# A change to a kernel

A Trainium2 kernel in raw Bass. Each change is traced through the code before it is run; then its result is given, and at the end why.

## The inputs

From the reference program:

~~~python
kernel_name = 'mk_xattn_ffn_d1_seqx_r8_371e19'
~~~

The reference program's inputs, by name, type and shape:

~~~text
x: float32 [32, 64, 128]
ctx_1024: float32 [32, 64, 128]
L0_xattn_Wq: float32 [128, 128]
L0_xattn_bq: float32 [128]
L0_xattn_Wk: float32 [128, 128]
L0_xattn_bk: float32 [128]
L0_xattn_Wv: float32 [128, 128]
L0_xattn_bv: float32 [128]
L0_ffn_gate_w: float32 [128, 8]
L0_ffn_gate_b: float32 [8]
L0_ffn_w1: float32 [8, 128, 1024]
L0_ffn_b1: float32 [8, 1024]
L0_ffn_w2: float32 [8, 512, 128]
L0_ffn_b2: float32 [8, 128]
~~~

## The kernel

This version passes the check below. Parts that the changes do not touch are left out, as marked.

~~~python
from contextlib import ExitStack
import numpy as np
import concourse.bass as bass
from concourse import mybir
F32 = mybir.dt.float32
F32R = mybir.dt.float32r
BF16 = mybir.dt.bfloat16
I32 = mybir.dt.int32
ALU = mybir.AluOpType
ACT = mybir.ActivationFunctionType
AX = mybir.AxisListType.X
P = 128
BATCH, SEQ, D = 32, 64, 128
TOK = BATCH * SEQ
NT = TOK // P
G = NT // 2
SLOTS = SEQ // 2
E = 8
FF = 512
FC = FF // P
CH = 2
XT = 256
MAX_TILES = (CH * TOK - E) // XT + E
HALVES = XT // P
AHEAD = 3
NCOL = HALVES * (MAX_TILES + AHEAD)
HOT_STARTS = (0, NT // 4, NT // 2, NT - NT // 4, NT - NT // 8)
HOT_PARTS = tuple(zip(HOT_STARTS, HOT_STARTS[1:] + (NT,)))
QUAD = D // 4
TURNS = (range(0, 4), range(4, 8), range(8, 12), range(12, 14), range(14, NT))
NEG = -3.0e38
LN_EPS = 1e-5
BACK = ((0, 3), (3, 8), (8, 13), (13, NT))
LOGISTIC_R, LOGISTIC_N = 3.9, 10
NYQ_SCALE = float(np.exp(3j * 1.5 * np.arctan(np.log(SLOTS + 1e-10))).real) / SEQ
BF16_ONE = 0x3F80
_W = [("ident", 128), ("fwd", 2 * 128), ("alt", 2 * 2), ("wave", 1), ("dc", 3 * 128),
# ... lines 38 to 43 left out
NCONST = _at
NFIRST = COL["inv"][0]
FROM_RE = {(0, 0, 0): (0, 1), (0, 0, 1): (2, 1), (1, 0, 0): (2, -1), (1, 0, 1): (0, 1),
           (0, 1, 0): (1, 1), (0, 1, 1): (3, 1), (1, 1, 0): (3, 1), (1, 1, 1): (1, -1)}
FROM_IM = {(0, 0, 0): (1, -1), (0, 0, 1): (3, -1), (1, 0, 0): (3, -1), (1, 0, 1): (1, 1),
           (0, 1, 0): (0, 1), (0, 1, 1): (2, 1), (1, 1, 0): (2, -1), (1, 1, 1): (0, 1)}
def constants():
# ... lines 51 to 55 left out
    def put(name, v):
        c[:, COL[name][0]:COL[name][1]] = np.asarray(v, np.float64).reshape(P, -1)
# ... lines 58 to 82 left out
    put("wave", np.tile(1.0 + 0.1 * wave, 2))
# ... lines 84 to 86 left out
    put("iota", np.tile(np.arange(P), (P, 1)))
    put("pcol", np.arange(P)[:, None] + P * np.arange(CH)[None, :])
    put("rev", np.tile(E - np.arange(E), (P, 1)))
    put("steps", np.tile(XT * np.arange(E), (P, 1)))
# ... lines 91 to 104 left out
class Steps:
    def __init__(self, eng, sem):
        self.eng, self.sem, self.n, self.base = eng, sem, 0, 0
    def done(self, ins):
        ins.then_inc(self.sem, 1)
        self.n += 1
    def settle(self):
        self.eng.wait_ge(self.sem, self.base + self.n)
    def enter(self, at, per_body):
        self.start, self.per_body = self.n, per_body
        self.base, self.n = self.start + at * per_body, 0
    def leave(self, times):
        assert self.n == self.per_body, (self.n, self.per_body)
        self.base, self.n = 0, self.start + times * self.per_body
def build(nc, x, ctx_in, wq, bq, wk, bk, wv, bv, gate_w, gate_b, w1, b1, w2, b2, cst, nyq, out, mem_scale):
    xn_dram = nc.dram_tensor("xn_rows", [TOK, D], F32, kind="Internal").ap()
    y_rows = CH * TOK + P * NCOL
    y_dram = nc.dram_tensor("y_rows", [y_rows, D], F32, kind="Internal").ap()
    tiles = lambda ap: ap.rearrange("(t p) d -> p t d", p=P)
    x_t, ctx_t, out_t, xn_t = tiles(x), tiles(ctx_in), tiles(out), tiles(xn_dram)
    with ExitStack() as ctx:
        def sb(name, shape, dt=F32):
            return ctx.enter_context(nc.sbuf_tensor(name, shape, dt))
        def sem(name):
            return ctx.enter_context(nc.semaphore(name))
        const = sb("const", [P, NCONST])
        shared_a = sb("shared_a", [P, NT * P])
        nyq_inv = shared_a[:, 0:NT * P // 2]
        xq = sb("xq", [P, CH, NT, D])
        x_sb, q_sb = xq[:, 0], xq[:, 1]
        ctx_sb = sb("ctx_sb", [P, NT, D])
        x1_sb = sb("x1_sb", [P, NT, D])
# ... lines 137 to 142 left out
        warm = sb("warm", [P, 2 * D], BF16)
# ... lines 144 to 147 left out
        gb_sb = sb("gb_sb", [P, 1, E])
        w1_hi = sb("w1_hi", [P, E, 2 * FF], F32R)
        w1_lo = sb("w1_lo", [P, E, 2 * FF], F32R)
        w1_spare = sb("w1_spare", [P, 2, 2 * FF])
        w2_sb = sb("w2_sb", [P, E * FC, D])
        pair_in = lambda ap: ap.rearrange("p (e t) d -> p e (t d)", e=2)
        w1_pair = [pair_in(x1_sb[:]), w1_spare[:], pair_in(x_sb), pair_in(q_sb)]
        b1_rows = sb("b1_rows", [E * 2 * FC, P])
        b2_sb = sb("b2_sb", [P, E, D])
        b1_col = sb("b1_col", [P, E * 2 * FC])
        stats = sb("stats", [P, NT, 6])
        tok = sb("tok", [P, 16, NT])
        spec = sb("spec", [P, 2, 2, 2, P])
        spec_n = sb("spec_n", [P, 2, BATCH])
        q_basis = sb("q_basis", [P, 2, 256])
# ... lines 163 to 191 left out
        slot = sb("slot", [P, CH * NT])
        slot_i = sb("slot_i", [P, 3, CH * NT], I32)
        slot_f = sb("slot_f", [P, 2, CH * NT], BF16)
        iota_b = sb("iota_b", [P, P], BF16)
        hot_lo = shared_a[:].bitcast(BF16).rearrange("p (n q) -> p n q", q=P)
        hot_hi = basis[:].rearrange("p s m d -> p (s m d)")[:, 0:CH * NT * NCOL // 2].bitcast(BF16).rearrange(
            "p (n c) -> p n c", c=NCOL)
        hot_val = shared_b[:].bitcast(BF16).rearrange("p (n a c) -> p n a c", a=2, c=NCOL)
        by_choice = lambda ap: ap.rearrange("p (j t) a c -> p j t a c", j=CH)
        row = sb("row", [P, 6, NCOL])
        lists_all = sb("lists_all", [P, MAX_TILES + 2 * AHEAD, 2, HALVES], I32)
        taken, taken_a = sb("taken", [1, 2]), sb("taken_a", [1, 1])
        lists_now = sb("lists_now", [P, 2, 2, HALVES], I32)
        xg, y_sb = spec[:, 0], spec[:, 1]
        xT_hi = sb("xT_hi", [P, XT], F32R)
        xT_lo = sb("xT_lo", [P, XT], F32R)
        act, silu = prod1, prod2
        x_now = sb("x_now", [P, HALVES, D])
        y_in = xq[:].rearrange("p j t d -> p (j t) d").rearrange("p (t j) d -> p t j d", j=CH)
        x1T = res = ctx_sb
        x1T_bank = lambda t: t // 4 if t < NT - 2 else 0
        bank = ctx.enter_context(nc.psum_tensor("bank", [P, 8, 512], F32))
        def C(name, rows=P):
            return const[0:rows, COL[name][0]:COL[name][1]]
        def mat_steps(half, m2):
            h = half[:].rearrange("p (i q) (r c d) -> p i q r c d", i=2, r=2, d=QUAD)
            m = m2[:].rearrange("p i r (c d) -> p i (r c) d", d=QUAD)
            return ((m[:, 0, 0:2], h[:, 0, 0, 0], h[:, 0, 1, 1], ALU.subtract),
                    (m[:, 0, 2:4], h[:, 0, 0, 1, ::-1], h[:, 0, 1, 0, ::-1], ALU.add),
                    (m[:, 1, 2:4], h[:, 1, 0, 1], h[:, 1, 1, 0], ALU.add),
                    (m[:, 1, 0], h[:, 1, 0, 0, 1], h[:, 1, 1, 1, 1], ALU.subtract),
                    (m[:, 1, 1], h[:, 1, 1, 1, 0], h[:, 1, 0, 0, 0], ALU.subtract))
        def sum_steps(m2, s):
            n0, n1 = (m2[:, i].rearrange("p r (c d) -> p (r c) d", d=QUAD) for i in range(2))
            at = s.rearrange("p (n d) -> p n d", d=QUAD)
            pairs = lambda n: n.rearrange("p (r c) d -> p r c d", r=2)
            add = s[:, 0:6 * QUAD].rearrange("p (r c d) -> p r c d", r=2, d=QUAD)[:, :, 0:3:2]
            return ((add, pairs(n0), pairs(n1), ALU.add),
                    (at[:, 6:9:2], n1[:, 0:2], n0[:, 0:2], ALU.subtract),
                    (at[:, 1:8:6][:, ::-1], n0[:, 2:4], n1[:, 2:4], ALU.subtract))
        const_in, rest_in, ctx_in_s, w_in, small_in = (sem(n) for n in ("const_in", "rest_in", "ctx_in", "w_in", "small_in"))
        x_in = [sem(f"x_in{c}") for c in range(2)]
        bias_in, b1_in, w1_hi_ready, w1_ready = (sem(n) for n in ("bias_in", "b1_in", "w1_hi_ready", "w1_ready"))
        w1_in = [sem(f"w1_in{i}") for i in range(4)]
        ident_ready, bias_split, warm_ready, w1_first_hi = (sem(n) for n in ("ident_ready", "bias_split", "warm_ready", "w1_first_hi"))
        w2_in, nyq_in, padded, nyq_split, casts_ready = (sem(n) for n in ("w2_in", "nyq_in", "padded", "nyq_split", "casts_ready"))
        w_turned, basis_ready, parts_ready, bias_ready, b1_turned, b1_ready = (
            sem(n) for n in ("w_turned", "basis_ready", "parts_ready", "bias_ready", "b1_turned", "b1_ready"))
        v_step, p_step, a_step = sem("v_step"), sem("p_step"), sem("a_step")
        var_ready, sd_ready, norm_ready, exp_ready, scale_ready = (
            sem(n) for n in ("var_ready", "sd_ready", "norm_ready", "exp_ready", "scale_ready"))
        q_ready, nyq_dft, nyq_spec, nyq_proj, nyq_q, nyq_sums = (
            sem(n) for n in ("q_ready", "nyq_dft", "nyq_spec", "nyq_proj", "nyq_q", "nyq_sums"))
        q_basis_ready, last_sums = sem("q_basis_ready"), sem("last_sums")
        dft_done, spec_ready, qk_done, v_done, prod1_ready, half1_ready, prod2_ready, half2_ready, sums_ready, att_done, x1_ready = (
            sem(n) for n in ("dft_done", "spec_ready", "qk_done", "v_done", "prod1_ready", "half1_ready", "prod2_ready",
                             "half2_ready", "sums_ready", "att_done", "x1_ready"))
        var2_ready, sd2_ready, scale2_ready, xn_ready, xn_out, x1_turned, x1T_ready, gate_done = (
            sem(n) for n in ("var2_ready", "sd2_ready", "scale2_ready", "xn_ready", "xn_out", "x1_turned",
                             "x1T_ready", "gate_done"))
        gap_ready, gap_exp, rowsum_ready, counted, bounds_ready, hot_hi_ready, hot_p_ready, hot_c_ready, hots_ready, listed, rows_ready = (
            sem(n) for n in ("gap_ready", "gap_exp", "rowsum_ready", "counted", "bounds_ready", "hot_hi_ready", "hot_p_ready", "hot_c_ready", "hots_ready",
                             "listed", "rows_ready"))
        gathered = [[sem(f"gathered{par}{h}") for h in range(HALVES)] for par in range(2)]
        scattered = [[sem(f"scattered{par}{h}") for h in range(HALVES)] for par in range(2)]
        x_moved, xT_turned, xT_hi_ready, xT_ready, up_done, silu_ready, act_ready, down_done, y_ready = (
            sem(n) for n in ("x_moved", "xT_turned", "xT_hi_ready", "xT_ready", "up_done", "silu_ready", "act_ready", "down_done", "y_ready"))
        lists_taken = sem("lists_taken")
        y_in_s = [sem(f"y_in{c}") for c in range(4)]
        p_ready, second_ready, res_ready, out_done = (sem(n) for n in ("p_ready", "second_ready", "res_ready", "out_done"))
        block = ctx.enter_context(nc.Block())
        @block.sync
        def _(sp):
            for c in range(2):
                sp.dma_start(x_sb[:, 8 * c:8 * c + 8, :], x_t[:, 8 * c:8 * c + 8, :]).then_inc(x_in[c], 16)
            sp.dma_start(ctx_sb[:], ctx_t).then_inc(ctx_in_s, 16)
            sp.wait_ge(x_in[1], 16)
            sp.dma_start(w1_pair[0], w1[0:2].rearrange("e d h -> d e h")).then_inc(w1_in[0], 16)
            sp.dma_start(const[:, NFIRST:], cst[:, NFIRST:]).then_inc(rest_in, 16)
            sp.dma_start(nyq_inv, nyq).then_inc(nyq_in, 16)
            def load_w1(i):
                sp.dma_start(w1_pair[i], w1[2 * i:2 * i + 2].rearrange("e d h -> d e h")).then_inc(w1_in[i], 16)
            load_w1(1)
            sp.dma_start(b2_sb[:].rearrange("p e d -> p (e d)"),
                         b2.rearrange("e d -> (e d)").partition_broadcast(P)).then_inc(small_in, 16)
            sp.dma_start(w2_sb[:], w2.rearrange("e (c f) d -> f (e c) d", f=P)).then_inc(w2_in, 16)
            sp.wait_ge(x1_ready, G)
            load_w1(2)
            for c in range(4):
                sp.wait_ge(xn_ready, 4 * (c + 1))
                sp.dma_start(xn_t[:, 4 * c:4 * c + 4, :], q_sb[:, 4 * c:4 * c + 4, :]).then_inc(xn_out, 16)
            sp.wait_ge(xn_out, 64)
            load_w1(3)
            sp.wait_ge(bounds_ready, 1)
            last = sp.value_load(bounds[0:1, E - 1:E], min_val=E, max_val=MAX_TILES)
            for h in range(HALVES):
                sp.wait_ge(scattered[0][h], ((last + 1) // 2) * 16 + 16)
                sp.wait_ge(scattered[1][h], (last // 2) * 16 + 32)
            sp.wait_ge(w1_ready, E)
            y_back = y_dram[0:CH * TOK].rearrange("(p t j) d -> p t j d", t=NT, j=CH)
            for c, (first, end) in enumerate(BACK):
                sp.dma_start(y_in[:, first:end], y_back[:, first:end]).then_inc(y_in_s[c], 16)
            for c, (first, end) in enumerate(BACK):
                sp.wait_ge(res_ready, c + 1)
                sp.dma_start(out_t[:, first:end, :], res[:, first:end, :]).then_inc(out_done, 16)
            sp.wait_ge(out_done, 64)
        @block.scalar
        def _(a):
# ... lines 300 to 302 left out
            for i, b in enumerate((bq, bk, bv)):
                a.dma_start(bias_col[:, i:i + 1], b.unsqueeze(1)).then_inc(bias_in, 16)
            a.dma_start(b1_rows[:], b1.rearrange("e (c f) -> (e c) f", f=P)).then_inc(b1_in, 16)
            a.dma_start(gw_sb[:], gate_w).then_inc(small_in, 16)
            a.dma_start(gb_sb[:, 0, :], gate_b.partition_broadcast(P)).then_inc(small_in, 16)
            a.wait_ge(var_ready, 1)
            nc.scalar.activation(tok[:, 3, :], tok[:, 2, :], ACT.Sqrt).then_inc(sd_ready, 1)
            nc.scalar.activation(tok[:, 6, :], tok[:, 1, :], ACT.Sqrt, scale=float(D)).then_inc(sd_ready, 1)
            nc.scalar.activation(taken_a[:], tok[0:1, 2, 0:1], ACT.Exp)
            a.wait_ge(norm_ready, 1)
# ... lines 313 to 315 left out
            def to_basis(m, table):
                for (r, ri, c), (part, sign) in table.items():
                    at = r * 128 + ri * 64 + c * QUAD
                    nc.scalar.activation(basis[:, :, m, at:at + QUAD], turned[:, :, part * QUAD:(part + 1) * QUAD],
                                         ACT.Copy, scale=float(sign)).then_inc(basis_ready, 1)
            to_basis(0, FROM_RE)
            to_basis(1, FROM_IM)
            def high_part(e):
                if e % 2 == 0:
                    a.wait_ge(w1_in[e // 2], 16)
                nc.scalar.activation(w1_hi[:, e, :], w1_pair[e // 2][:, e % 2, :], ACT.Copy).then_inc(w1_hi_ready, 1)
            a.wait_ge(scale_ready, 1)
            def normalise(tiles):
                for t in tiles:
                    nc.scalar.activation(q_sb[:, t, :], x_sb[:, t, :], ACT.Identity,
                                         bias=tok[:, 10, t:t + 1], scale=tok[:, 9, t:t + 1]).then_inc(q_ready, 1)
            def keep_spectra(g, par):
                a.wait_ge(dft_done, g + 1)
                nc.scalar.activation(spec[:, par].rearrange("p s r n -> p (s r n)"), bank[:, par, :],
                                     ACT.Copy).then_inc(spec_ready, 1)
            def keep_q(g, par):
                a.wait_ge(qk_done, g + 1)
                nc.scalar.activation(q_basis[:, par, :], bank[:, 2 + par, 0:256], ACT.Copy).then_inc(q_basis_ready, 1)
# ... lines 339 to 365 left out
            nc.scalar.activation(taken_a[:], C("pcol", 1)[:, 0:1], ACT.Sqrt)
            def keep_x1T(n, tiles):
                a.wait_ge(x1_turned, n)
                k = len(tiles)
                nc.scalar.activation(x1T[:, tiles[0]:tiles[0] + k, :].rearrange("p t n -> p (t n)"),
                                     bank[:, x1T_bank(tiles[0]), 0:k * P], ACT.Copy).then_inc(x1T_ready, 1)
            for n, tiles in enumerate(TURNS):
                keep_x1T(n + 1, tiles)
            a.wait_ge(var2_ready, 1)
            nc.scalar.activation(tok[:, 3, :], tok[:, 2, :], ACT.Sqrt).then_inc(sd2_ready, 1)
            a.wait_ge(scale2_ready, 1)
            for t in range(NT):
                nc.scalar.activation(q_sb[:, t, :], x1_sb[:, t, :], ACT.Identity,
                                     bias=tok[:, 10, t:t + 1], scale=tok[:, 4, t:t + 1]).then_inc(xn_ready, 1)
            a.wait_ge(gap_ready, 1)
            nc.scalar.activation(tok[:, 13, :], tok[:, 12, :], ACT.Exp).then_inc(gap_exp, 1)
            for j in range(CH):
                n = slice(j * NT, (j + 1) * NT)
                a.wait_ge(hot_hi_ready, j + 1)
                nc.scalar.activation(hot_val[:, n, 0, :], hot_hi[:, n], ACT.Copy, scale=C("pcol")[:, j:j + 1]).then_inc(hot_p_ready, 1)
            for t in range(NT):
                nc.scalar.activation(by_choice(hot_val)[:, :, t, 1, :], hot_hi.rearrange("p (j t) c -> p j t c", j=CH)[:, :, t, :],
                                     ACT.Copy, scale=float(t + 1)).then_inc(hot_c_ready, 1)
            for e in range(4, E):
                high_part(e)
            nc.scalar.activation(taken_a[:], C("pcol", 1)[:, 0:1], ACT.Silu)
            def keep_xT_hi(n):
                a.wait_ge(xT_turned, n + 1)
                nc.scalar.activation(xT_hi[:], bank[:, 4, 0:XT], ACT.Copy).then_inc(xT_hi_ready, 1)
            a.wait_ge(bounds_ready, 1)
            ends = [a.value_load(bounds[0:1, e:e + 1], min_val=e + 1, max_val=MAX_TILES) for e in range(E)]
# ... lines 397 to 412 left out
        def _(v):
            st = Steps(v, v_step)
            def op(fn, *args, **kw):
                if st.n:
                    st.settle()
                st.done(fn(*args, **kw))
            tt, ts, stt, cp = nc.vector.tensor_tensor, nc.vector.tensor_scalar, nc.vector.scalar_tensor_tensor, nc.vector.tensor_copy
            def ln_moments(part):
                me, mo, ve, vo = (stats[:, part, j] for j in (1, 4, 2, 5))
                st.done(tt(tok[:, 0, part], me, mo, ALU.add))
                st.done(tt(tok[:, 1, part], me, mo, ALU.subtract))
                st.done(tt(tok[:, 2, part], ve, vo, ALU.add))
                st.settle()
                st.done(ts(tok[:, 0, part], tok[:, 0, part], 0.5, None, ALU.mult))
                st.done(tt(tok[:, 1, part], tok[:, 1, part], tok[:, 1, part], ALU.mult))
                op(stt, tok[:, 1, part], tok[:, 1, part], D / 4.0, tok[:, 2, part], ALU.mult, ALU.add)
                st.settle()
                st.done(ts(tok[:, 2, part], tok[:, 1, part], 1.0 / D, LN_EPS, ALU.mult, ALU.add))
                return ts(tok[:, 1, part], tok[:, 1, part], 1.0 / D, None, ALU.mult)
            def ln_rstd(part):
                st.done(nc.vector.reciprocal(tok[:, 4, part], tok[:, 3, part]))
                op(tt, tok[:, 5, part], tok[:, 4, part], tok[:, 4, part], ALU.mult)
                op(tt, tok[:, 5, part], tok[:, 5, part], tok[:, 2, part], ALU.mult)
                op(ts, tok[:, 5, part], tok[:, 5, part], -0.5, 1.5, ALU.mult, ALU.add)
                op(tt, tok[:, 4, part], tok[:, 4, part], tok[:, 5, part], ALU.mult)
            every = slice(0, NT)
            nc.vector.memset(warm[:], 0.0).then_inc(warm_ready, 1)
            for pad in (bbasis[:], nyq_parts[:].rearrange("p q n -> p (q n)")):
                nc.vector.memset(pad, 0.0).then_inc(padded, 1)
# ... lines 442 to 448 left out
            v.wait_ge(const_in, 16)
            cp(ident_b[:], C("ident")).then_inc(ident_ready, 1)
            cp(dc9[:].rearrange("p i n -> p (i n)"), C("dc")).then_inc(bias_ready, 1)
            v.wait_ge(var_ready, 1)
            v.wait_ge(sd_ready, 2)
# ... lines 454 to 465 left out
            st.settle()
            stt(tok[:, 10, :], tok[:, 9, :], -1.0, tok[:, 0, :], ALU.mult, ALU.mult).then_inc(scale_ready, 1)
            v.wait_ge(parts_ready, 1)
            parts = bank[0:9, 5, 128:256]
            for (r, ri, c), (part, sign) in FROM_RE.items():
                at = r * 128 + ri * 64 + c * QUAD
                ts(bbasis[0:9, at:at + QUAD], parts[:, part * QUAD:(part + 1) * QUAD], float(sign), None,
                   ALU.mult).then_inc(bias_ready, 1)
            def low_part(e):
                if e < 2:
                    v.wait_ge(w1_first_hi, e + 1)
                else:
                    v.wait_ge(w1_hi_ready, e - 1)
                tt(w1_lo[:, e, :], w1_pair[e // 2][:, e % 2, :], w1_hi[:, e, :].bitcast(F32), ALU.subtract).then_inc(w1_ready, 1)
            v.wait_ge(w1_in[0], 16)
            for e in range(2):
                cp(w1_hi[:, e, :], w1_pair[0][:, e, :]).then_inc(w1_first_hi, 1)
            for e in range(2):
                low_part(e)
            v.wait_ge(b1_turned, 1)
            cp(b1_col[:], bank[:, 3, 0:E * 2 * FC]).then_inc(b1_ready, 1)
            def multiply(left, right, prod, rows=P):
                n = prod.shape[1]
                for j in range(2):
                    l = left[:, :, j * QUAD:(j + 1) * QUAD].unsqueeze(2).to_broadcast([rows, n, 4, QUAD])
                    r = right[:, 128 * j:128 * j + 128].rearrange("p (m c) -> p m c", c=QUAD).unsqueeze(
                        1).to_broadcast([rows, n, 4, QUAD])
                    o = prod[:, :, 128 * j:128 * j + 128].rearrange("p n (m c) -> p n m c", c=QUAD)
                    last = tt(o, l, r, ALU.mult)
                return last
            def combine(half, dst):
                h = half[:].rearrange("p (i q) n -> p i q n", i=2)
                st.done(tt(dst[:, :, 0, :], h[:, :, 0, 0:64], h[:, :, 1, 64:128], ALU.subtract))
                st.done(tt(dst[:, :, 1, :], h[:, :, 0, 64:128], h[:, :, 1, 0:64], ALU.add))
            def residual(g, par):
                v.wait_ge(att_done, g + 1)
                pair = bass.ds(2 * g, 2)
                tt(x1_sb[:, pair, :], x_sb[:, pair, :], bank[:, 6 + par, 0:256].rearrange("p (t d) -> p t d", t=2),
                   ALU.add).then_inc(x1_ready, 1)
            def residual_stats(g):
                v.wait_ge(x1_ready, g + 1)
                for j in range(2):
                    st.done(nc.vector.bn_stats(stats[:, bass.ds(2 * g + j, 1), :], x1_sb[:, bass.ds(2 * g + j, 1), :]))
            def add_halves(prod, half):
                st.done(tt(half[:], prod[:, :, 0:128], prod[:, :, 128:256], ALU.add))
            def stage(g, par, residuals, beside=None):
                qk = bank[:, 2 + par, :].rearrange("p (s n) -> p s n", s=2)
                left = q_basis[:, par, :].rearrange("p (n d) -> p n d", n=4)
# ... lines 514 to 533 left out
            def split_nyquist():
                v.wait_ge(nyq_sums, 4)
                st.done(ts(nyq_parts[0:BATCH], sums_n[:], NYQ_SCALE, None, ALU.mult))
                op(stt, nyq_rest[:], sums_n[:], NYQ_SCALE, nyq_parts[0:BATCH], ALU.mult, ALU.subtract)
                op(cp, nyq_mid[:], nyq_rest[:])
                st.settle()
                cp(nyq_parts[BATCH:2 * BATCH], nyq_mid[:]).then_inc(nyq_split, 1)
                tt(nyq_parts[2 * BATCH:3 * BATCH], nyq_rest[:], nyq_mid[:], ALU.subtract).then_inc(nyq_split, 1)
            stage(3, 1, [], beside=split_nyquist)
# ... lines 543 to 556 left out
            st.settle()
            ln_moments(every).then_inc(var2_ready, 1)
            by_tile_e = lambda ap: ap.rearrange("p (t e) -> p t e", e=E)
            over_e = lambda ap: ap.unsqueeze(2).to_broadcast([P, NT, E])
            over_t = lambda ap: ap.unsqueeze(1).to_broadcast([P, NT, E])
            rev = over_t(C("rev"))
            v.wait_ge(gate_done, NT + 1)
            op(tt, logit2[:], over_e(tok[:, 0, :]), over_t(bank[:, 4, NT * E:(NT + 1) * E]), ALU.mult)
            op(tt, logit2[:], by_tile_e(bank[:, 4, 0:NT * E]), logit2[:], ALU.subtract)
            v.wait_ge(var2_ready, 1)
            v.wait_ge(sd2_ready, 1)
            ln_rstd(every)
            st.settle()
            stt(tok[:, 10, :], tok[:, 4, :], -1.0, tok[:, 0, :], ALU.mult, ALU.mult).then_inc(scale2_ready, 1)
            op(tt, logit2[:], logit2[:], over_e(tok[:, 4, :]), ALU.mult)
            v.wait_ge(small_in, 48)
            op(tt, logit[:], logit2[:], gb_sb[:].to_broadcast([P, NT, E]), ALU.add)
            def choose(src, best, onehot):
                op(nc.vector.tensor_reduce, best, src, AX, ALU.max)
                op(tt, rt[:, 0], src, over_e(best), ALU.is_equal)
                op(tt, rt[:, 1], rt[:, 0], rev, ALU.mult)
                op(nc.vector.tensor_reduce, tok[:, 14, :], rt[:, 1], AX, ALU.max)
                op(tt, onehot, rev, over_e(tok[:, 14, :]), ALU.is_equal)
# ... lines 580 to 588 left out
            st.settle()
            cp(rowsum[:], ranks[:, :, NT - 1]).then_inc(rowsum_ready, 1)
            v.wait_ge(counted, 1)
            op(cp, ex[:, 0, :], bank[:, 3, E:2 * E])
# ... lines 593 to 597 left out
            op(tt, ex[:, 3, :], ex[:, 2, :], ex[:, 1, :], ALU.subtract)
            cp(bounds[:], ex[:, 2, :]).then_inc(bounds_ready, 1)
            op(stt, ex[:, 4, :], ex[:, 3, :], float(XT), bank[:, 3, 0:E], ALU.mult, ALU.add)
            op(tt, slot_e[:], ranks[:], chosen[:], ALU.subtract)
            op(tt, slot_e[:], slot_e[:], ex[:, 4, :].unsqueeze(2).to_broadcast([P, E, NT]), ALU.add)
            st.settle()
            for j in range(CH):
                st.done(tt(rt[:, 2 + j], hot[:, j], slot_e[:].rearrange("p e t -> p t e"), ALU.mult))
            st.settle()
            for j in range(CH):
                st.done(nc.vector.tensor_reduce(slot[:, j * NT:(j + 1) * NT], rt[:, 2 + j], AX, ALU.add))
            op(cp, slot_i[:, 0, :], slot[:])
            st.settle()
            st.done(ts(slot_i[:, 1, :], slot_i[:, 0, :], 7, None, ALU.logical_shift_right))
            st.done(ts(slot_i[:, 2, :], slot_i[:, 0, :], P - 1, None, ALU.bitwise_and))
            op(cp, slot_f[:], slot_i[:, 1:3, :])
            st.settle()
            v.wait_ge(casts_ready, 3)
            for j in range(CH):
                n = slice(j * NT, (j + 1) * NT)
                shape_hi = [P, NT, NCOL]
                tt(hot_hi[:, n], iota_b[:, 0:NCOL].unsqueeze(1).to_broadcast(shape_hi),
                   slot_f[:, 0, n].unsqueeze(2).to_broadcast(shape_hi), ALU.is_equal).then_inc(hot_hi_ready, 1)
            slot_lo = slot_f[:, 1, :].rearrange("p (j t) -> p j t", j=CH)
            for first, end in HOT_PARTS:
                shape_lo = [P, CH, end - first, P]
                tt(hot_lo.rearrange("p (j t) q -> p j t q", j=CH)[:, :, first:end],
                   iota_b[:].unsqueeze(1).unsqueeze(1).to_broadcast(shape_lo),
                   slot_lo[:, :, first:end].unsqueeze(3).to_broadcast(shape_lo), ALU.is_equal).then_inc(hots_ready, 1)
            by_tile = lambda ap: ap.rearrange("p (t h) -> p t h", h=HALVES)
            v.wait_ge(listed, 1)
            op(cp, row[:, 5, :], bank[:, 7, 0:NCOL])
            st.settle()
            st.done(stt(row[:, 0, :], bank[:, 7, NCOL:2 * NCOL], float(P), row[:, 5, :], ALU.mult, ALU.add))
            st.done(ts(row[:, 3, :], row[:, 5, :], float(P), float(-P), ALU.is_ge, ALU.mult))
            op(stt, row[:, 4, :], row[:, 0, :], float(-P), row[:, 3, :], ALU.add, ALU.add)
            st.done(stt(row[:, 1, :], bank[:, 7, NCOL:2 * NCOL], 0.0, C("dummy"), ALU.is_equal, ALU.mult))
            st.settle()
            ts(lists_all[:, 0:MAX_TILES + AHEAD, 0, :], by_tile(row[:, 4, :]), 0.0, None, ALU.max).then_inc(rows_ready, 1)
            op(ts, row[:, 5, :], row[:, 5, :], float(NT), -1.0, ALU.mult, ALU.add)
            op(tt, row[:, 5, :], row[:, 5, :], bank[:, 7, NCOL:2 * NCOL], ALU.add)
            op(stt, row[:, 2, :], row[:, 3, :], (CH * NT - 1.0 / P) / CH, row[:, 5, :], ALU.mult, ALU.add)
            st.settle()
            stt(lists_all[:, AHEAD:, 1, :], by_tile(row[:, 2, :]), float(CH), by_tile(row[:, 1, :]), ALU.mult, ALU.add).then_inc(rows_ready, 1)
            def keep_xT(n):
                v.wait_ge(xT_hi_ready, n + 1)
                tt(xT_lo[:], bank[:, 4, 0:XT], xT_hi[:].bitcast(F32), ALU.subtract).then_inc(xT_ready, 1)
            def move_x(n):
                cp(x_now[:], xg[:, bass.ds(n % 2, 1)].rearrange("p o h d -> p (o h) d")).then_inc(x_moved, 1)
            def end_of(e):
                return v.value_load(bounds[0:1, e:e + 1], min_val=e + 1, max_val=MAX_TILES)
            v.wait_ge(bounds_ready, 1)
            ends = [end_of(0), end_of(1)]
            v.wait_ge(w1_ready, 2)
            for e in range(2, 4):
                low_part(e)
            for h in range(HALVES):
                v.wait_ge(gathered[0][h], 16)
            move_x(0)
            keep_xT(0)
            for h in range(HALVES):
                v.wait_ge(gathered[1][h], 16)
            move_x(1)
            ends.append(end_of(2))
            for e in range(E):
                with v.Fori(ends[e - 1] if e else 0, ends[e]) as t:
                    v.wait_ge(down_done, t + 1)
                    for c in range(FC):
                        v.wait_ge(silu_ready, FC * t + c + 1)
                        stt(act[:, c, :], bank[:, c, 0:XT], b1_col[:, e * 2 * FC + c:e * 2 * FC + c + 1],
                            silu[:, c, :], ALU.add, ALU.mult).then_inc(act_ready, 1)
                    keep_xT(t + 1)
                    v.wait_ge(down_done, t + 2)
                    for h in range(HALVES):
                        v.wait_ge(scattered[0][h], (t // 2) * 16 + 16)
                        v.wait_ge(scattered[1][h], ((t + 1) // 2) * 16 + 16)
                    tt(y_sb[:, bass.ds(t % 2, 1)].rearrange("p o h d -> p (o h) d"), bank[:, 5:7, 0:D],
                       b2_sb[:, e:e + 1, :].to_broadcast([P, HALVES, D]), ALU.add).then_inc(y_ready, 1)
                    for h in range(HALVES):
                        v.wait_ge(gathered[0][h], (t // 2) * 16 + 32)
                        v.wait_ge(gathered[1][h], ((t + 1) // 2) * 16 + 16)
                    move_x(t + 2)
                if e < 4:
                    low_part(e + 4)
                if e + 3 < E:
                    ends.append(end_of(e + 3))
            v.wait_ge(gap_exp, 1)
            op(ts, tok[:, 5, :], tok[:, 13, :], 1.0, None, ALU.add)
            op(nc.vector.reciprocal, tok[:, 6, :], tok[:, 5, :])
            st.settle()
# ... lines 688 to 697 left out
        def _(p):
# ... lines 699 to 702 left out
            def chain(fn, *args):
                if st.n:
                    st.settle()
                st.done(fn(*args))
# ... lines 707 to 726 left out
            def product_n(left, right):
                for j in range(2):
                    l = left[:, :, j * QUAD:(j + 1) * QUAD].unsqueeze(2).to_broadcast([BATCH, 2, 4, QUAD])
                    r = right[:, 128 * j:128 * j + 128].rearrange("p (m c) -> p m c", c=QUAD).unsqueeze(
                        1).to_broadcast([BATCH, 2, 4, QUAD])
                    st.done(tt(prod_n[:, :, 128 * j:128 * j + 128].rearrange("p n (m c) -> p n m c", c=QUAD), l, r, ALU.mult))
                st.settle()
                st.done(tt(half_n[:], prod_n[:, :, 0:128], prod_n[:, :, 128:256], ALU.add))
                st.settle()
            def combine_n(dst):
                tt(dst[:, 0, :], half_n[:, 0, 0:64], half_n[:, 1, 64:128], ALU.subtract).then_inc(nyq_sums, 1)
                tt(dst[:, 1, :], half_n[:, 0, 64:128], half_n[:, 1, 0:64], ALU.add).then_inc(nyq_sums, 1)
# ... lines 739 to 745 left out
            combine_n(sums_n)
            for g in range(2, G - 1):
                finish(g, g % 2)
            for n, (par, h) in enumerate((par, h) for par, h in ((0, 0), (0, 1), (1, 0), (1, 1), (1, 0), (1, 1))):
                at = CH * TOK + P * HALVES * MAX_TILES + 32 * n
                p.dma_start(y_dram[at:at + 32], const[0:32, 0:D]).then_inc(scattered[par][h], 16)
            p.wait_ge(bounds_ready, 1)
            last = p.value_load(bounds[0:1, E - 1:E], min_val=E, max_val=MAX_TILES)
            p.wait_ge(rows_ready, 1)
            def take_waits(cell):
                tt(taken[:, cell:cell + 1], C("pcol", 1)[:, 0:1], C("pcol", 1)[:, 0:1], ALU.add)
            def gather(par, offsets):
                for h in range(HALVES):
                    nc.gpsimd.indirect_dma_start(
                        out=xg[:, par, h, :], out_offset=None, in_=xn_dram,
                        in_offset=bass.IndirectOffsetOnAxis(ap=offsets[:, h:h + 1], axis=0)).then_inc(gathered[par][h], 16)
            def take_lists(t, par, pair):
                p.wait_ge(x_moved, t + 2)
                for h in range(HALVES):
                    p.wait_ge(scattered[par][h], 16 * pair + 16 * (1 + par))
                nc.gpsimd.tensor_copy(lists_now[:, par], lists_all[:, bass.ds(t + AHEAD, 1)].rearrange(
                    "p o k h -> p (o k) h")).then_inc(lists_taken, 1)
                p.wait_ge(lists_taken, t + 1)
            def scatter(t, par):
                p.wait_ge(y_ready, t + 2)
                take_waits(1)
                for h in range(HALVES):
                    nc.gpsimd.indirect_dma_start(
                        out=y_dram, out_offset=bass.IndirectOffsetOnAxis(ap=lists_now[:, par, 1, h:h + 1], axis=0),
                        in_=y_sb[:, par, h, :], in_offset=None).then_inc(scattered[par][h], 16)
            p.wait_ge(xn_out, 64)
            gather(0, lists_all[:, 0, 0])
            gather(1, lists_all[:, 1, 0])
            p.wait_ge(x_moved, 1)
            gather(0, lists_all[:, 2, 0])
            p.wait_ge(rows_ready, 2)
            with p.Fori(0, last // 2) as i:
                for par in range(2):
                    t = 2 * i + par
                    take_lists(t, par, i)
                    take_waits(0)
                    gather(1 - par, lists_now[:, par, 0])
                    scatter(t, par)
            with p.If(last % 2 == 1):
                take_lists(last - 1, 0, last // 2)
                scatter(last - 1, 0)
        @block.tensor
        def _(pe):
            pe.sem_inc(act_ready, FC)
# ... lines 795 to 798 left out
            def keep_warm(times):
                for _ in range(times):
                    mm(bank[:, 0, 0:256], warm[:, 0:P], warm[:], start=True, stop=True)
            pe.wait_ge(warm_ready, 1)
            keep_warm(64)
            pe.wait_ge(const_in, 16)
# ... lines 805 to 807 left out
            last.then_inc(w_turned, 1)
            def nyquist(s, src, tiles):
                for t in tiles:
                    if s == 0:
                        pe.wait_ge(q_ready, t + 1)
                    last = mm(bank[:, 7, s * BATCH + 2 * t:s * BATCH + 2 * t + 2], src[:, t, :],
                              C("alt")[:, 2 * s:2 * s + 2], start=True, stop=True, skip_group_check=True)
                return last
# ... lines 816 to 825 left out
            def dft(g):
                if g >= 2:
                    pe.wait_ge(spec_ready, g - 1)
                y = bank[:, g % 2, :].rearrange("p (s r n) -> p s r n", s=2, r=2)
                for s, src in ((1, ctx_sb), (0, q_sb)):
                    if s == 0:
                        pe.wait_ge(q_ready, 2 * g + 2)
                    for j in range(2):
                        last = mm(y[:, s, :, 64 * j:64 * j + 64], src[:, 2 * g + j, :],
                                  C("fwd")[:, 128 * s:128 * s + 128].rearrange("p (r n) -> p r n", r=2), start=True, stop=True)
                last.then_inc(dft_done, 1)
# ... lines 837 to 868 left out
            def turn_x1(groups):
                for tiles in groups:
                    for t in tiles:
                        pe.wait_ge(x1_ready, t // 2 + 1)
                        at = (t - tiles[0]) * P
                        last = tr(bank[:, x1T_bank(t), at:at + P], x1_sb[:, t, :], ident)
                    last.then_inc(x1_turned, 1)
            def gate_sum():
                pe.wait_ge(prod2_ready, G - 1)
                pe.wait_ge(small_in, 48)
                mm(bank[:, 4, NT * E:(NT + 1) * E], C("ones"), gw_sb[:], start=True, stop=True).then_inc(gate_done, 1)
            def gate(groups):
                for tiles in groups:
                    pe.wait_ge(x1T_ready, TURNS.index(tiles) + 1)
                    for t in tiles:
                        mm(bank[:, 4, t * E:(t + 1) * E], x1T[:, t, :], gw_sb[:], start=True, stop=True).then_inc(gate_done, 1)
            dft(0)
            nyquist(1, ctx_sb, range(NT - 4, NT))
# ... lines 887 to 895 left out
            dft(2)
            nyquist(0, q_sb, range(12, NT)).then_inc(nyq_dft, 1)
            pe.wait_ge(nyq_spec, 1)
            for i in range(3):
# ... lines 900 to 933 left out
            ends = [pe.value_load(bounds[0:1, e:e + 1], min_val=e + 1, max_val=MAX_TILES) for e in range(E)]
            pe.wait_ge(hot_p_ready, CH)
            for t in range(NT):
                if t in HOT_STARTS:
                    pe.wait_ge(hots_ready, HOT_STARTS.index(t) + 1)
                pe.wait_ge(hot_c_ready, t + 1)
                for j in range(CH):
                    n = j * NT + t
                    last = mm(bank[:, 7, 0:2 * NCOL], hot_lo[:, n, :], hot_val[:, n].rearrange("p a c -> p (a c)"),
                              start=(n == 0), stop=(n == CH * NT - 1))
            last.then_inc(listed, 1)
            def turn_x():
                for h in range(HALVES):
                    last = tr(bank[:, 4, h * P:(h + 1) * P], x_now[:, h, :], ident)
                last.then_inc(xT_turned, 1)
            def heat(times):
                for _ in range(times):
                    mm(bank[:, 0, 0:256], ident, C("fwd"), start=True, stop=True)
            heat(6)
            pe.wait_ge(x_moved, 1)
            turn_x()
            heat(2)
            pe.wait_ge(w2_in, 16)
            for e in range(E):
                pe.wait_ge(w1_ready, e + 1)
                with pe.Fori(ends[e - 1] if e else 0, ends[e]) as t:
                    pe.wait_ge(xT_hi_ready, t + 1)
                    for c in range(FC):
# ... lines 962 to 970 left out
                        last.then_inc(up_done, 1)
                    pe.wait_ge(x_moved, t + 2)
                    turn_x()
                    pe.wait_ge(y_ready, t + 1)
# ... lines 975 to 980 left out
_INS = ["x", "ctx_1024", "L0_xattn_Wq", "L0_xattn_bq", "L0_xattn_Wk", "L0_xattn_bk", "L0_xattn_Wv", "L0_xattn_bv",
        "L0_ffn_gate_w", "L0_ffn_gate_b", "L0_ffn_w1", "L0_ffn_b1", "L0_ffn_w2", "L0_ffn_b2"]
def kernel(**inputs):
# ... lines 984 to 987 left out
    for name in _INS:
# ... lines 989 to 992 left out
        args.append(nc.dram_tensor(f"in_{name}", arr.shape, mybir.dt.from_np(arr.dtype), kind="ExternalInput").ap())
    cst, nyq, mem_scale = constants()
    for name, arr in (("const_table", cst), ("const_nyquist", nyq)):
        arrays[name] = arr
        args.append(nc.dram_tensor(name, arr.shape, F32, kind="ExternalInput").ap())
    out = nc.dram_tensor("out_0", (TOK, D), F32, kind="ExternalOutput").ap()
# ... lines 999 to 1002 left out
~~~

## The check

Each version is built for the chip and then run in the instruction-level simulator with its race detector on. The run must end, and the outputs must be finite and agree with the reference within bounds. A version can fail by a data race, a semaphore race, a deadlock, NaN or inf, wrong values, a read of memory that it has not written, or a refusal by the build. The simulator fills memory that was never written with NaN and refuses most reads of bytes that still belong to an earlier tile. The race detector takes semaphore waits and drains, with what follows from them, as order. Queue order serves between TensorE's matmuls and transposes, except in the row-tile case below; on another engine it does not order a compute instruction's write after an earlier compute instruction's read, whatever the distance. It also counts as data races, when nothing orders them, two engines on one PSUM bank and 32-partition quadrant, reads included; two matmuls from different row tiles of one tiling mode into one bank and quadrant; and two Pool instructions in which different Q7 cores both read or both write the same 16 partitions, the cores being counted from each operand's start partition. A wait on an engine's compute instruction covers its earlier compute instructions. Most reads of SBUF or PSUM bytes last written under another tensor's name are refused, padding included.

## Change 1, to the kernel above

~~~diff
--- before.py
+++ after.py
@@ -22,8 +22,9 @@
 XT = 256
 MAX_TILES = (CH * TOK - E) // XT + E
 HALVES = XT // P
-AHEAD = 3
-NCOL = HALVES * (MAX_TILES + AHEAD)
+LOADS = MAX_TILES + 2
+XRING = 8
+NCOL = HALVES * (MAX_TILES + 1)
 HOT_STARTS = (0, NT // 4, NT // 2, NT - NT // 4, NT - NT // 8)
 HOT_PARTS = tuple(zip(HOT_STARTS, HOT_STARTS[1:] + (NT,)))
 QUAD = D // 4
@@ -117,11 +118,11 @@
         assert self.n == self.per_body, (self.n, self.per_body)
         self.base, self.n = 0, self.start + times * self.per_body
 def build(nc, x, ctx_in, wq, bq, wk, bk, wv, bv, gate_w, gate_b, w1, b1, w2, b2, cst, nyq, out, mem_scale):
-    xn_dram = nc.dram_tensor("xn_rows", [TOK, D], F32, kind="Internal").ap()
+    x_dram = nc.dram_tensor("x_rows", [XT * LOADS, D], F32, kind="Internal").ap()
     y_rows = CH * TOK + P * NCOL
     y_dram = nc.dram_tensor("y_rows", [y_rows, D], F32, kind="Internal").ap()
     tiles = lambda ap: ap.rearrange("(t p) d -> p t d", p=P)
-    x_t, ctx_t, out_t, xn_t = tiles(x), tiles(ctx_in), tiles(out), tiles(xn_dram)
+    x_t, ctx_t, out_t, xs_t = tiles(x), tiles(ctx_in), tiles(out), tiles(x_dram)
     with ExitStack() as ctx:
         def sb(name, shape, dt=F32):
             return ctx.enter_context(nc.sbuf_tensor(name, shape, dt))
@@ -151,7 +152,7 @@
         w1_spare = sb("w1_spare", [P, 2, 2 * FF])
         w2_sb = sb("w2_sb", [P, E * FC, D])
         pair_in = lambda ap: ap.rearrange("p (e t) d -> p e (t d)", e=2)
-        w1_pair = [pair_in(x1_sb[:]), w1_spare[:], pair_in(x_sb), pair_in(q_sb)]
+        w1_pair = [pair_in(x1_sb[:]), w1_spare[:], pair_in(x_sb), w1_spare[:]]
         b1_rows = sb("b1_rows", [E * 2 * FC, P])
         b2_sb = sb("b2_sb", [P, E, D])
         b1_col = sb("b1_col", [P, E * 2 * FC])
@@ -199,10 +200,11 @@
         hot_val = shared_b[:].bitcast(BF16).rearrange("p (n a c) -> p n a c", a=2, c=NCOL)
         by_choice = lambda ap: ap.rearrange("p (j t) a c -> p j t a c", j=CH)
         row = sb("row", [P, 6, NCOL])
-        lists_all = sb("lists_all", [P, MAX_TILES + 2 * AHEAD, 2, HALVES], I32)
+        lists_all = sb("lists_all", [P, NCOL], I32)
         taken, taken_a = sb("taken", [1, 2]), sb("taken_a", [1, 1])
-        lists_now = sb("lists_now", [P, 2, 2, HALVES], I32)
-        xg, y_sb = spec[:, 0], spec[:, 1]
+        lists_now = sb("lists_now", [P, 2, HALVES], I32)
+        y_sb = spec[:, 1]
+        x_ring = ctx_sb[:].rearrange("p (k h) d -> p k h d", h=HALVES)
         xT_hi = sb("xT_hi", [P, XT], F32R)
         xT_lo = sb("xT_lo", [P, XT], F32R)
         act, silu = prod1, prod2
@@ -246,13 +248,14 @@
         dft_done, spec_ready, qk_done, v_done, prod1_ready, half1_ready, prod2_ready, half2_ready, sums_ready, att_done, x1_ready = (
             sem(n) for n in ("dft_done", "spec_ready", "qk_done", "v_done", "prod1_ready", "half1_ready", "prod2_ready",
                              "half2_ready", "sums_ready", "att_done", "x1_ready"))
-        var2_ready, sd2_ready, scale2_ready, xn_ready, xn_out, x1_turned, x1T_ready, gate_done = (
-            sem(n) for n in ("var2_ready", "sd2_ready", "scale2_ready", "xn_ready", "xn_out", "x1_turned",
+        var2_ready, sd2_ready, scale2_ready, xn_ready, slots_ready, x1_turned, x1T_ready, gate_done = (
+            sem(n) for n in ("var2_ready", "sd2_ready", "scale2_ready", "xn_ready", "slots_ready", "x1_turned",
                              "x1T_ready", "gate_done"))
         gap_ready, gap_exp, rowsum_ready, counted, bounds_ready, hot_hi_ready, hot_p_ready, hot_c_ready, hots_ready, listed, rows_ready = (
             sem(n) for n in ("gap_ready", "gap_exp", "rowsum_ready", "counted", "bounds_ready", "hot_hi_ready", "hot_p_ready", "hot_c_ready", "hots_ready",
                              "listed", "rows_ready"))
-        gathered = [[sem(f"gathered{par}{h}") for h in range(HALVES)] for par in range(2)]
+        dispatched = sem("dispatched")
+        x_loaded = [sem(f"x_loaded{par}") for par in range(2)]
         scattered = [[sem(f"scattered{par}{h}") for h in range(HALVES)] for par in range(2)]
         x_moved, xT_turned, xT_hi_ready, xT_ready, up_done, silu_ready, act_ready, down_done, y_ready = (
             sem(n) for n in ("x_moved", "xT_turned", "xT_hi_ready", "xT_ready", "up_done", "silu_ready", "act_ready", "down_done", "y_ready"))
@@ -277,11 +280,16 @@
             sp.dma_start(w2_sb[:], w2.rearrange("e (c f) d -> f (e c) d", f=P)).then_inc(w2_in, 16)
             sp.wait_ge(x1_ready, G)
             load_w1(2)
-            for c in range(4):
-                sp.wait_ge(xn_ready, 4 * (c + 1))
-                sp.dma_start(xn_t[:, 4 * c:4 * c + 4, :], q_sb[:, 4 * c:4 * c + 4, :]).then_inc(xn_out, 16)
-            sp.wait_ge(xn_out, 64)
+            sp.wait_ge(w1_ready, 4)
             load_w1(3)
+            sp.wait_ge(dispatched, CH * NT * 16)
+            for t in range(LOADS):
+                par = t % 2
+                if t >= 2:
+                    sp.wait_ge(x_loaded[par], t // 2 * 16)
+                if t >= XRING:
+                    sp.wait_ge(x_moved, t - XRING + 1)
+                sp.dma_start(x_ring[:, t % XRING], xs_t[:, HALVES * t:HALVES * t + HALVES, :]).then_inc(x_loaded[par], 16)
             sp.wait_ge(bounds_ready, 1)
             last = sp.value_load(bounds[0:1, E - 1:E], min_val=E, max_val=MAX_TILES)
             for h in range(HALVES):
@@ -606,8 +614,8 @@
             st.settle()
             for j in range(CH):
                 st.done(nc.vector.tensor_reduce(slot[:, j * NT:(j + 1) * NT], rt[:, 2 + j], AX, ALU.add))
-            op(cp, slot_i[:, 0, :], slot[:])
-            st.settle()
+            cp(slot_i[:, 0, :], slot[:]).then_inc(slots_ready, 1)
+            v.wait_ge(slots_ready, 1)
             st.done(ts(slot_i[:, 1, :], slot_i[:, 0, :], 7, None, ALU.logical_shift_right))
             st.done(ts(slot_i[:, 2, :], slot_i[:, 0, :], P - 1, None, ALU.bitwise_and))
             op(cp, slot_f[:], slot_i[:, 1:3, :])
@@ -624,39 +632,35 @@
                 tt(hot_lo.rearrange("p (j t) q -> p j t q", j=CH)[:, :, first:end],
                    iota_b[:].unsqueeze(1).unsqueeze(1).to_broadcast(shape_lo),
                    slot_lo[:, :, first:end].unsqueeze(3).to_broadcast(shape_lo), ALU.is_equal).then_inc(hots_ready, 1)
-            by_tile = lambda ap: ap.rearrange("p (t h) -> p t h", h=HALVES)
+            v.wait_ge(w1_ready, 2)
+            for e in range(2, 4):
+                low_part(e)
             v.wait_ge(listed, 1)
             op(cp, row[:, 5, :], bank[:, 7, 0:NCOL])
             st.settle()
             st.done(stt(row[:, 0, :], bank[:, 7, NCOL:2 * NCOL], float(P), row[:, 5, :], ALU.mult, ALU.add))
             st.done(ts(row[:, 3, :], row[:, 5, :], float(P), float(-P), ALU.is_ge, ALU.mult))
-            op(stt, row[:, 4, :], row[:, 0, :], float(-P), row[:, 3, :], ALU.add, ALU.add)
             st.done(stt(row[:, 1, :], bank[:, 7, NCOL:2 * NCOL], 0.0, C("dummy"), ALU.is_equal, ALU.mult))
-            st.settle()
-            ts(lists_all[:, 0:MAX_TILES + AHEAD, 0, :], by_tile(row[:, 4, :]), 0.0, None, ALU.max).then_inc(rows_ready, 1)
             op(ts, row[:, 5, :], row[:, 5, :], float(NT), -1.0, ALU.mult, ALU.add)
             op(tt, row[:, 5, :], row[:, 5, :], bank[:, 7, NCOL:2 * NCOL], ALU.add)
             op(stt, row[:, 2, :], row[:, 3, :], (CH * NT - 1.0 / P) / CH, row[:, 5, :], ALU.mult, ALU.add)
             st.settle()
-            stt(lists_all[:, AHEAD:, 1, :], by_tile(row[:, 2, :]), float(CH), by_tile(row[:, 1, :]), ALU.mult, ALU.add).then_inc(rows_ready, 1)
+            stt(lists_all[:], row[:, 2, :], float(CH), row[:, 1, :], ALU.mult, ALU.add).then_inc(rows_ready, 1)
+            for e in range(4, E):
+                low_part(e)
             def keep_xT(n):
                 v.wait_ge(xT_hi_ready, n + 1)
                 tt(xT_lo[:], bank[:, 4, 0:XT], xT_hi[:].bitcast(F32), ALU.subtract).then_inc(xT_ready, 1)
             def move_x(n):
-                cp(x_now[:], xg[:, bass.ds(n % 2, 1)].rearrange("p o h d -> p (o h) d")).then_inc(x_moved, 1)
+                cp(x_now[:], x_ring[:, bass.ds(n % XRING, 1)].rearrange("p o h d -> p (o h) d")).then_inc(x_moved, 1)
             def end_of(e):
                 return v.value_load(bounds[0:1, e:e + 1], min_val=e + 1, max_val=MAX_TILES)
             v.wait_ge(bounds_ready, 1)
             ends = [end_of(0), end_of(1)]
-            v.wait_ge(w1_ready, 2)
-            for e in range(2, 4):
-                low_part(e)
-            for h in range(HALVES):
-                v.wait_ge(gathered[0][h], 16)
+            v.wait_ge(x_loaded[0], 16)
             move_x(0)
             keep_xT(0)
-            for h in range(HALVES):
-                v.wait_ge(gathered[1][h], 16)
+            v.wait_ge(x_loaded[1], 16)
             move_x(1)
             ends.append(end_of(2))
             for e in range(E):
@@ -673,12 +677,9 @@
                         v.wait_ge(scattered[1][h], ((t + 1) // 2) * 16 + 16)
                     tt(y_sb[:, bass.ds(t % 2, 1)].rearrange("p o h d -> p (o h) d"), bank[:, 5:7, 0:D],
                        b2_sb[:, e:e + 1, :].to_broadcast([P, HALVES, D]), ALU.add).then_inc(y_ready, 1)
-                    for h in range(HALVES):
-                        v.wait_ge(gathered[0][h], (t // 2) * 16 + 32)
-                        v.wait_ge(gathered[1][h], ((t + 1) // 2) * 16 + 16)
+                    v.wait_ge(x_loaded[0], (t // 2) * 16 + 32)
+                    v.wait_ge(x_loaded[1], ((t + 1) // 2) * 16 + 16)
                     move_x(t + 2)
-                if e < 4:
-                    low_part(e + 4)
                 if e + 3 < E:
                     ends.append(end_of(e + 3))
             v.wait_ge(gap_exp, 1)
@@ -749,43 +750,32 @@
             for n, (par, h) in enumerate((par, h) for par, h in ((0, 0), (0, 1), (1, 0), (1, 1), (1, 0), (1, 1))):
                 at = CH * TOK + P * HALVES * MAX_TILES + 32 * n
                 p.dma_start(y_dram[at:at + 32], const[0:32, 0:D]).then_inc(scattered[par][h], 16)
+            p.wait_ge(slots_ready, 1)
+            for n in range(CH * NT):
+                if n < NT:
+                    p.wait_ge(xn_ready, n + 1)
+                nc.gpsimd.indirect_dma_start(
+                    out=x_dram, out_offset=bass.IndirectOffsetOnAxis(ap=slot_i[:, 0, n:n + 1], axis=0),
+                    in_=q_sb[:, n % NT, :], in_offset=None).then_inc(dispatched, 16)
             p.wait_ge(bounds_ready, 1)
             last = p.value_load(bounds[0:1, E - 1:E], min_val=E, max_val=MAX_TILES)
-            p.wait_ge(rows_ready, 1)
-            def take_waits(cell):
-                tt(taken[:, cell:cell + 1], C("pcol", 1)[:, 0:1], C("pcol", 1)[:, 0:1], ALU.add)
-            def gather(par, offsets):
-                for h in range(HALVES):
-                    nc.gpsimd.indirect_dma_start(
-                        out=xg[:, par, h, :], out_offset=None, in_=xn_dram,
-                        in_offset=bass.IndirectOffsetOnAxis(ap=offsets[:, h:h + 1], axis=0)).then_inc(gathered[par][h], 16)
             def take_lists(t, par, pair):
-                p.wait_ge(x_moved, t + 2)
                 for h in range(HALVES):
                     p.wait_ge(scattered[par][h], 16 * pair + 16 * (1 + par))
-                nc.gpsimd.tensor_copy(lists_now[:, par], lists_all[:, bass.ds(t + AHEAD, 1)].rearrange(
-                    "p o k h -> p (o k) h")).then_inc(lists_taken, 1)
+                nc.gpsimd.tensor_copy(lists_now[:, par], lists_all[:, bass.ds(HALVES * t, HALVES)]).then_inc(lists_taken, 1)
                 p.wait_ge(lists_taken, t + 1)
             def scatter(t, par):
                 p.wait_ge(y_ready, t + 2)
-                take_waits(1)
+                tt(taken[:, 0:1], C("pcol", 1)[:, 0:1], C("pcol", 1)[:, 0:1], ALU.add)
                 for h in range(HALVES):
                     nc.gpsimd.indirect_dma_start(
-                        out=y_dram, out_offset=bass.IndirectOffsetOnAxis(ap=lists_now[:, par, 1, h:h + 1], axis=0),
+                        out=y_dram, out_offset=bass.IndirectOffsetOnAxis(ap=lists_now[:, par, h:h + 1], axis=0),
                         in_=y_sb[:, par, h, :], in_offset=None).then_inc(scattered[par][h], 16)
-            p.wait_ge(xn_out, 64)
-            gather(0, lists_all[:, 0, 0])
-            gather(1, lists_all[:, 1, 0])
-            p.wait_ge(x_moved, 1)
-            gather(0, lists_all[:, 2, 0])
-            p.wait_ge(rows_ready, 2)
+            p.wait_ge(rows_ready, 1)
             with p.Fori(0, last // 2) as i:
                 for par in range(2):
-                    t = 2 * i + par
-                    take_lists(t, par, i)
-                    take_waits(0)
-                    gather(1 - par, lists_now[:, par, 0])
-                    scatter(t, par)
+                    take_lists(2 * i + par, par, i)
+                    scatter(2 * i + par, par)
             with p.If(last % 2 == 1):
                 take_lists(last - 1, 0, last // 2)
                 scatter(last - 1, 0)
@@ -949,7 +939,8 @@
             def heat(times):
                 for _ in range(times):
                     mm(bank[:, 0, 0:256], ident, C("fwd"), start=True, stop=True)
-            heat(6)
+            pe.wait_ge(dispatched, CH * NT * 16)
+            heat(20)
             pe.wait_ge(x_moved, 1)
             turn_x()
             heat(2)
~~~

### Trace

1. Hunks in order.
- Constants: `AHEAD` goes; `LOADS = MAX_TILES + 2`, `XRING = 8`, `NCOL = HALVES * (MAX_TILES + 1)`. `MAX_TILES` = (4096-8)//256 + 8 = 23, so `LOADS` = 25 and `NCOL` = 48 (was 52).
- DRAM: `xn_rows` (2048 rows) becomes `x_rows` with 256*25 = 6400 rows.
- `w1_pair[3]` moves from `q_sb` to `w1_spare`.
- `lists_all` and `lists_now` shrink; `x_ring` is a view of `ctx_sb`, 8 slots of [2, D]; `xg` is gone.
- Semaphores: `slots_ready`, `dispatched`, `x_loaded` come; `xn_out`, `gathered` go.
- SP: the xn store is removed; `load_w1(3)` waits on `w1_ready` 4; a loop of 25 ring loads is added.
- Vector: `slots_ready`; low parts 2 to 7 move ahead of the expert loop; row arithmetic is trimmed; `move_x` reads the ring.
- Pool: 32 indirect scatters into `x_dram`; the gathers go.
- TensorE: a wait on `dispatched`, then `heat(20)`.

2. `w1_spare` reuse. Are experts 2 and 3 finished with it when `load_w1(3)` writes? `low_part(2)` and `low_part(3)` read it and bring `w1_ready` to 3 and 4. Each waits first on `w1_hi_ready` for the matching `high_part`. `sp.wait_ge(w1_ready, 4)` therefore covers both readers. Does the wait form a cycle? Those low parts follow the hots and need no SP work beyond `load_w1(1)`. `high_part(6)` waits on `w1_in[3]`, and `low_part(6)` comes after it. No cycle appears.

3. Dispatch indices. `slot_i[:, 0, n]` holds the slot of choice n//16 for token tile n%16, and the source is `q_sb[:, n % NT, :]`. Slots stay below 23*256 = 5888, inside 6400. Row r lies in `xs_t` at partition r%128, tile r//128, which matches `hot_lo` (slot & 127) and `hot_hi` (slot >> 7). The first 16 scatters wait on `xn_ready` n+1, and the later 16 reread those tiles. `slots_ready` covers the offsets. Both waits on `dispatched` ask for the full 32*16 = 512, so partial counts from shared increments cannot pass them.

4. Ring waits. t=2 waits on `x_loaded[0]` 16. t=8 waits on `x_loaded[0]` 64 and `x_moved` 1, so slot 0 was copied out. t=24 waits on `x_loaded[0]` 192 and `x_moved` 17. Could `x_moved` stop short? The 4096 assignments need at least 16 tiles and the moves number last+2, so at least 18. On the reader side, in trip t=0, `move_x(2)` waits on `x_loaded[0]` 32, which is loads 0 and 2. In trip t=1, `move_x(3)` waits on `x_loaded[1]` 32, loads 1 and 3. With last=23, `move_x(24)` waits on 11*16+32 = 208, the thirteenth even load. The counts agree.

5. Who writes every byte that the ring loads read? `x_dram` is a new name. Its only writers are the 32 indirect scatters, 32*128 = 4096 rows in all. An omitted unchanged line cannot write a tensor that did not exist before. The loop reads `xs_t[:, HALVES * t:HALVES * t + HALVES, :]` for t=0..24, which is all 6400 rows. At least 2304 rows are read without ever having been written.

6. Does the old code's protection survive? The removed line `ts(lists_all[:, 0:MAX_TILES + AHEAD, 0, :], ..., 0.0, None, ALU.max)` clamped an empty slot's row to 0, so a padding slot gathered a real, finite row of `xn_dram`. Nothing replaces it. An expert with, say, 500 tokens leaves rows 500 to 511 of its region unwritten, and the load of its second tile brings them in. Even with no padding, tiles `last` and `last + 1` have no written row, and `move_x(t + 2)` copies both: at t = last-1 it copies tile last+1.

7. How far does this go? The DMA reads never-written contents, NaN in this simulator; if the simulator does not refuse that read, they go into `ctx_sb`. `cp(x_now[:], x_ring[...])` reads them, `tr(bank[:, 4, ...], x_now[:, h, :], ident)` turns them, then `xT_hi`, `xT_lo` and the up matmuls follow. If the transpose is pure data movement, each bad token stays in its own column, and its y row goes to a dummy row that is not read back. If it is evaluated as a product with the identity, NaN spreads over the tile. The definition of `tr` is left out. Either way an instruction consumes bytes that the kernel never wrote, which the check lists as a failure.

8. End of the ring against `res`. `x1T = res = ctx_sb`, and `res` is written at the end by lines left out but unchanged. Are loads 23 and 24 complete by then? SP's last waits are `x_loaded[1]` 176 at t=23 and `x_loaded[0]` 192 at t=24, so it never waits for those two. Vector's last trip waits on `x_loaded[0]` ((last-1)//2)*16+32, which reaches 208 only with last=23, and on `x_loaded[1]` (last//2)*16+16, which reaches 192 only from last=22. With last near 20, none of these waits covers loads 23 and 24 into slots 7 and 0. The Trainium skill states that DMA completion is not FIFO per issuing engine. Whether this is a second fault, a data race met after the expert loop, rests on the waits ahead of the `res` writes, which are left out.

9. Pool lists. `take_lists` drops the `x_moved` wait, which guarded the gather buffer that is gone. `lists_now[:, par]` is reread only after `scattered[par][h]` reaches 16*i + 16*(1+par), which counts the initial dummy stores (1 for par 0, 2 for par 1) and i scatters. `rows_ready` 1 covers the single `lists_all` write. The dummy stores end 192 rows into the 256 rows left past tile 23. Closed.

10. Other aliasing. `x_ring` writes begin after `dispatched`, which follows `slots_ready` and hence the gate matmuls that read x1T. `y_in` over `q_sb` comes after SP's own wait on `dispatched`, and over `x_sb` after `w1_ready` E. Both hold.

11. Weighing. The unwritten rows are read on every schedule and for every routing, and they are met first, at an early padded tile load or the copy out of the ring. A race over `ctx_sb` would need last below 23 and come later. The forecast is a failure through a read of never-written `x_dram` rows; the same fault could instead be reported as NaN on the way.

Verdict before the run: it reads memory that it has not written, or goes out of bounds (chance of passing: 10 in 100).

### Result

The version failed with a data race.

~~~text
RaceCondition: Single-core race (core 0)
READ(slot) without proper synchronization with prior op WRITE(slot) which is DVE instruction #204, but this READ is only synchronized with DVE instructions through #203.
Prior Instruction I-1014 : DVE TensorReduce wait:S[v_step]>=132 out=[dt.float32@slot_set:[[32, 128], [1, 16]]] in=[dt.float32@sums_set+256:[[896, 128], [8, 16], [1, 8]]] op=AluOpType.add axis=AxisListType.X  update:S[v_step]++1
Current Instruction I-1016 : DVE TensorCopy out=[dt.int32@slot_i_set:[[96, 128], [1, 32]]] in=[dt.float32@slot_set:[[32, 128], [1, 32]]]  update:S[slots_ready]++1
~~~

## Trying a fix

The message names a read-after-write on `slot`. DVE instruction #204, I-1014, is the TensorReduce for `j` = 0: it writes 16 columns from `rt[:, 2]` and adds 1 to `v_step`; its wait for 132 covers the earlier multiplies. I-1016, the TensorCopy into `slot_i[:, 0, :]`, reads all 32 columns but is ordered only through #203. The change turned `op(cp, ...)`, which settles first, into a bare `cp`; the later `slots_ready` wait comes after the read. A repair must wait for both reductions before the copy, so `st.settle()` belongs between them. The ring may hold the same slip, use without the producer's wait: no wait on `x_loaded` always covers loads 23 and 24 before `res` reuses `ctx_sb`. SP should await 13 even and 12 odd loads.

~~~diff
--- before.py
+++ after.py
@@ -291,4 +291,6 @@
                     sp.wait_ge(x_moved, t - XRING + 1)
                 sp.dma_start(x_ring[:, t % XRING], xs_t[:, HALVES * t:HALVES * t + HALVES, :]).then_inc(x_loaded[par], 16)
+            for par in range(2):
+                sp.wait_ge(x_loaded[par], (LOADS + 1 - par) // 2 * 16)
             sp.wait_ge(bounds_ready, 1)
             last = sp.value_load(bounds[0:1, E - 1:E], min_val=E, max_val=MAX_TILES)
@@ -615,4 +617,5 @@
             for j in range(CH):
                 st.done(nc.vector.tensor_reduce(slot[:, j * NT:(j + 1) * NT], rt[:, 2 + j], AX, ALU.add))
+            st.settle()
             cp(slot_i[:, 0, :], slot[:]).then_inc(slots_ready, 1)
             v.wait_ge(slots_ready, 1)
~~~

The settle makes the copy wait for both reductions, without changing the `v_step` count. The ring waits ask for 208 and 192, exactly what 25 loads give, and stand before the `y_in` loads on which the `res` writes likely depend. Neither can deadlock once the loads are issued. The unwritten `x_dram` rows of trace step 5 remain; if the simulator refuses them, or their NaN spreads through `tr`, the run fails there. Chance of passing: 48 in 100.

The patched version produced NaN or inf.

~~~text
NonfiniteError: x_rows has 30208 nan elements, 92.1875%
~~~

### A second try, on top of the first

The race on `slot` no longer shows; the run now stops at a fault it had hidden, the unwritten rows of trace steps 5 and 6. The message counts 30208 NaN elements of `x_rows` as 92.1875%, so the access holds 32768 elements: 256 rows of 128, one ring load. Of these 236 rows were never written and 20 were dispatched. The 32 scatters write 4096 rows, the 25 loads read 6400, and the clamp that gave padding a real row is gone. A repair must give every row a finite value before the scatters. Copying `x` over `x_dram` does so in four copies: three of 2048 rows and one of 256. Pool must await all 64 counts before the first scatter, lest a copy overwrite a dispatched row.

~~~diff
--- before.py
+++ after.py
@@ -256,4 +256,5 @@
                              "listed", "rows_ready"))
         dispatched = sem("dispatched")
+        x_filled = sem("x_filled")
         x_loaded = [sem(f"x_loaded{par}") for par in range(2)]
         scattered = [[sem(f"scattered{par}{h}") for h in range(HALVES)] for par in range(2)]
@@ -279,4 +280,7 @@
                          b2.rearrange("e d -> (e d)").partition_broadcast(P)).then_inc(small_in, 16)
             sp.dma_start(w2_sb[:], w2.rearrange("e (c f) d -> f (e c) d", f=P)).then_inc(w2_in, 16)
+            for first in range(0, XT * LOADS, TOK):
+                n = min(TOK, XT * LOADS - first)
+                sp.dma_start(x_dram[first:first + n], x[0:n]).then_inc(x_filled, 16)
             sp.wait_ge(x1_ready, G)
             load_w1(2)
@@ -754,4 +758,5 @@
                 at = CH * TOK + P * HALVES * MAX_TILES + 32 * n
                 p.dma_start(y_dram[at:at + 32], const[0:32, 0:D]).then_inc(scattered[par][h], 16)
+            p.wait_ge(x_filled, 64)
             p.wait_ge(slots_ready, 1)
             for n in range(CH * NT):
~~~

All 6400 rows hold finite data before the scatters put 4096 dispatched rows over them, so no load should meet NaN. Padding rows yield outputs sent only to dummy rows. The copies need no earlier result, so the wait for 64 cannot deadlock. One semaphore is added, while the change removed five and added four, so the total equals the original. Remaining risks are a build refusal of the DRAM copies and an order fault later in the expert loop. Chance of passing: 72 in 100.

The patched version passed the check.

The last run confirms that the three repairs together pass; it was not made on a chip. The settle and the fill cure the two reported faults. The ring waits were never tested alone, so the run does not prove them needed; their bearing on `res` rests on left-out lines, as the forecast's "likely" says. With the fill, the scatters must also wait for four whole copies. Filling every row before the scatters is one repair, not the only one as the second try's "must" has it: the rule asks only that a row be written before a load reads it.

## Why change 1 failed

The check and the Trainium skill's VectorE page give the rule: queue order on VectorE does not make a read after a write safe; a semaphore wait does. Before the change, `op` supplied it. The second fault's rule is that every row read must have been written; the clamp to row 0 had ensured it.

A chip is exposed too. The page measured a `tensor_copy` directly behind its producer reading a stale tail, the position of the second reduce. One intervening op removed staleness there, so the named pair alone is the milder one. Stale slots would misplace rows; this kernel on a chip: not run.

The trace in hindsight. Step 3 went wrong. It says "`slots_ready` covers the offsets", which orders the scatters after the copy, but assumes that the copy has complete input. Step 1 reduced this hunk to "Vector: `slots_ready`", so losing `op` was never examined. The printed `op` body, with `if st.n: st.settle()`, and the two `st.done(nc.vector.tensor_reduce(...))` above show the missing wait.

Step 11's "met first" is therefore wrong. The unwritten rows of steps 5 and 6 are real, and once the race was cured the next run stopped at them, with the NaN report that step 11 named as the alternative. That run does not settle how far NaN would spread in step 7.

Step 8's arithmetic holds, but `last` and the `res` writes are not printed. The patched version adds waits for loads 23 and 24, so its run does not show whether they were needed.

Step 2's "need no SP work beyond `load_w1(1)`" is also inexact: the hots follow `v.wait_ge(small_in, 48)`, and 16 of that count come from the `b2_sb` load that SP issues after `load_w1(1)`. That load stands before `sp.wait_ge(w1_ready, 4)`, so the absence of a cycle there is unaffected.

Step 1's "low parts 2 to 7 move ahead of the expert loop" is inexact too: the code before the change already ran parts 2 and 3 ahead of that loop, and only parts 4 to 7 leave it.

To carry over. When an edit replaces a helper that waits before issuing with a bare VectorE instruction so as to attach another semaphore, check what the helper waited for: a wait on the new increment orders later readers, not the instruction's own inputs.
